# A change to a kernel

A Trainium2 kernel in raw Bass. Each change is traced through the code before it is run; then its result is given, and at the end why.

## The inputs

From the reference program:

~~~python
kernel_name = 'mk_metaformer_d1_conv_nchw128_r2_7d71d3'
_drawn_inputs = setup_inputs
def setup_inputs(seed: int=0):
    np.random.seed(seed)
    _w = jnp.asarray
    def _rec_inputs():
        import jax
        import jax.numpy as jnp
        _gk = jax.random.key(seed)
        x = 7.22e-05 + 1 * jax.random.normal(jax.random.fold_in(_gk, 1), (16, 64, 32, 32), jnp.float32)
        return x
    x = _rec_inputs()
    def _L0_conv_setup():
        import jax, jax.numpy as jnp
        import numpy as np
        from jax import lax
        def _conv2d_nchw(x, w, pad_h):
            return lax.conv_general_dilated(x, w, window_strides=(1, 1), padding=((pad_h, pad_h), (0, 0)), dimension_numbers=('NCHW', 'OIHW', 'NCHW'))
        key = jax.random.key(seed)
        ks = jax.random.split(key, 7)
        B, C, S, W = (16, 64, 32, 32)
        NH = 64
        return {'image': jax.random.normal(ks[0], (B, C, S, W), dtype=jnp.float32), 'w_itos': jax.random.normal(ks[1], (4 * NH, C, 3, 1), dtype=jnp.float32) * 0.05, 'b_itos': jax.random.normal(ks[2], (4 * NH,), dtype=jnp.float32) * 0.05, 'w_stos': jax.random.normal(ks[3], (4 * NH, NH, 3, 1), dtype=jnp.float32) * 0.05, 'b_stos': jax.random.normal(ks[4], (4 * NH,), dtype=jnp.float32) * 0.05, 'h0': jax.random.normal(ks[5], (NH, W, 1), dtype=jnp.float32), 'c0': jax.random.normal(ks[6], (NH, W, 1), dtype=jnp.float32)}
    _L0_conv_all = _L0_conv_setup()
    _L0_conv_in = {k: v for k, v in _L0_conv_all.items() if k in ('w_itos', 'b_itos', 'w_stos', 'b_stos', 'h0', 'c0')}
    del _L0_conv_all
    def _L0_ffn_setup():
        import jax, jax.numpy as jnp
        import numpy as np
        B, S, D, E, H, O, K = (256, 1024, 64, 32, 256, 64, 8)
        key = jax.random.key(seed)
        k0, k1, k2, k3 = jax.random.split(key, 4)
        x = jax.random.normal(k0, (B, S, D), dtype=jnp.float32)
        gate_w = jax.random.normal(k1, (E, D), dtype=jnp.float32) * (1.0 / np.sqrt(D))
        gate_b = jnp.zeros((E,), dtype=jnp.float32)
        weight1 = jax.random.uniform(k2, (E, D + 1, H), dtype=jnp.float32, minval=-1.0, maxval=1.0) * (1.0 / np.sqrt(D + 1))
        weight2 = jax.random.uniform(k3, (E, H + 1, O), dtype=jnp.float32, minval=-1.0, maxval=1.0) * (1.0 / np.sqrt(H + 1))
        return {'x': x, 'gate_w': gate_w, 'gate_b': gate_b, 'weight1': weight1, 'weight2': weight2}
    _L0_ffn_all = _L0_ffn_setup()
    _L0_ffn_in = {k: v for k, v in _L0_ffn_all.items() if k in ('gate_w', 'gate_b', 'weight1', 'weight2')}
    del _L0_ffn_all
    return {'x': x, 'L0_conv_w_itos': _L0_conv_in['w_itos'], 'L0_conv_b_itos': _L0_conv_in['b_itos'], 'L0_conv_w_stos': _L0_conv_in['w_stos'], 'L0_conv_b_stos': _L0_conv_in['b_stos'], 'L0_conv_h0': _L0_conv_in['h0'], 'L0_conv_c0': _L0_conv_in['c0'], 'L0_ffn_gate_w': _L0_ffn_in['gate_w'], 'L0_ffn_gate_b': _L0_ffn_in['gate_b'], 'L0_ffn_weight1': _L0_ffn_in['weight1'], 'L0_ffn_weight2': _L0_ffn_in['weight2']}
def setup_inputs(seed=0):
    import zlib
    import numpy as np
    out = dict(_drawn_inputs(seed))
    spreads = {'L0_ffn_gate_b': (0.0, 0.1)}
    factors = {'L0_conv_b_stos': 3.137,
     'L0_ffn_gate_w': 8.0,
     'L0_ffn_weight1': 8.0,
     'L0_ffn_weight2': 8.0}
    for name, (base, spread) in spreads.items():
        noise = np.random.default_rng([zlib.crc32(name.encode()), seed]).standard_normal(out[name].shape)
        drawn = base * np.exp(spread * noise) if base else spread * noise
        out[name] = jnp.asarray(drawn.astype(out[name].dtype))
    for name, factor in factors.items():
        out[name] = (out[name] * factor).astype(out[name].dtype)
    return out
~~~

## The kernel

This version passes the check below. Parts that the changes do not touch are left out, as marked.

~~~python
from contextlib import ExitStack
import concourse.bass as bass
from concourse import mybir
F32 = mybir.dt.float32
F16 = mybir.dt.float16
ACT = mybir.ActivationFunctionType
ALU = mybir.AluOpType
AX = mybir.AxisListType
B, C, S, W = 16, 64, 32, 32
E, K, H = 32, 8, 256
NB = B // 2
HALF_E = E // 2
COLS = NB * W
RT = 4
TOK = RT * W
NT = S // RT
NG = NB // 2
QUAD = 4
GATES = 4 * C
LAST = S - 1
GATE_ORDER = (3, 2, 0, 1)
O, F, I, G = range(4)
SWAPPED = (I, G)
PAD = W + 2
W_TAPS = ((1, 0), (1, 1), (1, 2), (0, 0), (0, 1))
N_TAPS = len(W_TAPS)
# ... lines 27 to 33 stand in the diff
X_LOADS = ((0, 1), (1, 2), (2, 4), (4, 8))
AHEAD = 3
def half(h):
    return slice(C * h, C * h + C)
def wait(eng, sem, value):
    if value > 0:
        eng.wait_ge(sem, value)
def metaformer(nc, x, w_itos, b_itos, w_stos, b_stos, h0, c0, gate_w, gate_b, w1, w2, out, scratch0, scratch1):
    ctx = ExitStack()
    with ctx:
        def sb(name, shape, dt=F32):
            return ctx.enter_context(nc.sbuf_tensor(name, shape, dt))
        def sem(name):
            return ctx.enter_context(nc.semaphore(name))
        ident = sb("ident", [128, 128])
# ... lines 49 to 54 left out
        bias = sb("bias", [128, 4])
# ... lines 56 to 58 left out
        gbias = sb("gbias", [128, 1])
        pow_exp = sb("pow_exp", [128, B])
# ... lines 61 to 64 left out
        xc = sb("xc", [128, NB, NT, TOK])
        st0 = sb("st0", [128, 2, B, BN])
        v0 = sb("v0", [128, 4, B])
# ... lines 68 to 72 left out
        x_split = sb("x_split", [128, 2, 2, RT * COLS], F16)
        x_hi, x_lo = ([x_split[:, p, m, :].rearrange("p (s c) -> p s c", s=RT) for p in range(2)] for m in range(2))
        h_hi = [sb(f"h_hi{p}", [128, NB, PAD], F16) for p in range(2)]
        h_lo = [sb(f"h_lo{p}", [128, NB, PAD], F16) for p in range(2)]
        sg_i = sb("sg_i", [128, COLS])
        h32 = sb("h32", [128, 2, COLS])
        cell = sb("cell", [128, 2, COLS])
        ig = sb("ig", [128, COLS])
        xtok = sb("xtok", [128, NT, B, C])
        st1 = sb("st1", [128, B, BN])
        v1 = sb("v1", [128, 4, B])
# ... lines 84 to 90 stand in the diff
        top_e = sb("top_e", [128, NG, K])
        gb_max = sb("gb_max", [128, NG])
        gb_sub = sb("gb_sub", [128, NG])
        esum = sb("esum", [128, NG])
# ... lines 95 to 102 stand in the diff
        hid = xtok[:, 0:2, :, :].rearrange("p a b c -> p (a b c)").rearrange("p (q h) -> p q h", h=H)
        hid_t = rb_xr[:, :, :].rearrange("p a (q k j) -> p (a q) k j", k=2, j=128)
# ... lines 105 to 122 stand in the diff
        HT_BANKS = psum[2:4] + psum[6:8]
        O_BANKS, OT_BANKS, OB_BANK = psum[0:2], psum[4:6], psum[0]
        Y_BANKS = psum[6:8] + psum[2:4] + [psum[1]] + psum[4:6] + [psum[0]]
        def ps_weights(n):
            return psum[W_BANKS[n]][:, GATES * (n % 2 if n < 2 else (n - 3) % 2 if n > 2 else 0):][:, 0:GATES]
        s_const = sem("s_const")
# ... lines 129 to 135 stand in the diff
        s_gate_kept = sem("s_gate_kept")
        s_raw_logits = sem("s_raw_logits")
        s_rsum = sem("s_rsum")
# ... lines 139 to 146 left out
        s_table = sem("s_table")
# ... lines 148 to 153 left out
        s_x_var = sem("s_x_var")
# ... lines 155 to 165 left out
        s_sg_o = sem("s_sg_o")
# ... lines 167 to 169 left out
        s_h32 = sem("s_h32")
        s_h_hi = sem("s_h_hi")
        s_h_lo = sem("s_h_lo")
        s_cell = sem("s_cell")
        s_fc = sem("s_fc")
        s_ig = sem("s_ig")
        s_x1 = sem("s_x1")
        s_x1_turned = sem("s_x1_turned")
        s_xtok = sem("s_xtok")
        s_x1_stats = sem("s_x1_stats")
        s_x1_var = sem("s_x1_var")
        s_r1 = sem("s_r1")
        s_xtok_scaled = sem("s_xtok_scaled")
        s_r1_spread = sem("s_r1_spread")
        s_r1_turned = sem("s_r1_turned")
        s_r1_kept = sem("s_r1_kept")
        s_r1_stored = sem("s_r1_stored")
# ... lines 187 to 194 stand in the diff
        s_exp = sem("s_exp")
        s_unpicked = sem("s_unpicked")
        s_pick = [sem(f"s_pick{g}") for g in range(NG)]
# ... lines 198 to 204 left out
        s_gelu = sem("s_gelu")
        s_hid_turned = sem("s_hid_turned")
        s_hid_t = sem("s_hid_t")
# ... lines 208 to 214 stand in the diff
        s_o_img_kept = sem("s_o_img_kept")
        s_out = [sem(f"s_out{p}") for p in range(YS)]
        x_cm = x.rearrange("(a b) c s w -> a c b (s w)", a=2)
        out_cm = out.rearrange("(a b) c s w -> a c b (s w)", a=2)
        block = ctx.enter_context(nc.Block())
        @block.sync
        def _(q):
# ... lines 222 to 254 left out
            for h in range(2):
                for n, b in enumerate((b_itos, b_stos)):
                    q.dma_start(b_rows[:, n, half(h)], b.rearrange("(g c) -> g c", c=C)).then_inc(s_bias_in, DMA)
            load_x(2)
            q.wait_ge(s_gate_zeroed, 1)
            for h in range(2):
                q.dma_start(gw_rows[E * h:E * h + E, C * h:C * h + C], gate_w).then_inc(s_gate_w_in, DMA)
            for k in range(QUAD):
                q.dma_start(gbias[E * k:E * k + E, :], gate_b.unsqueeze(1)).then_inc(s_gate_w_in, DMA)
            q.dma_start(b2_rows[:, :], w2[:, H, :]).then_inc(s_gate_w_in, DMA)
            spread_r0(1)
            load_x(3)
            for t in range(NT):
                if t + 2 < NT:
                    spread_r0(t + 2)
                if t > 0:
                    spread_r1(t - 1)
                if t == NT - 3:
                    for k in range(2):
# ... lines 274 to 285 stand in the diff
            p.memset(ident[:, :], 0.0).then_inc(s_const, 1)
            p.wait_ge(s_const, 1)
            p.affine_select(out=ident[:, :], in_=ident[:, :], compare_op=ALU.not_equal, fill=1.0,
                            base=0, pattern=[[-1, 128]], channel_multiplier=1).then_inc(s_const, 1)
            p.memset(pow_exp[:, :], -0.5).then_inc(s_const, 1)
            for par in range(2):
                p.memset(h_hi[par][:, :, :], 0.0).then_inc(s_const, 1)
                p.memset(h_lo[par][:, :, :], 0.0).then_inc(s_const, 1)
            p.memset(x_hi[1][:, RT - 1, :], 0.0).then_inc(s_const, 1)
# ... lines 295 to 304 stand in the diff
            def scale_rows(u, k):
                p.wait_ge(s_rb_in, 2 * DMA * u)
                p.wait_ge(s_x_lo, 2 * u + k - 1)
                toks = slice(2 * W * k, 2 * W * k + 2 * W)
                p.tensor_tensor(xr[:, 2 * k:2 * k + 2, :, :], xc[:, :, u, toks].rearrange("p b (s w) -> p s b w", w=W),
                                rb[:, :, toks].rearrange("p b (s w) -> p s b w", w=W), ALU.mult).then_inc(s_xr, 1)
            def lo_of_x(u, k):
                p.wait_ge(s_x_hi, 2 * u + k + 1)
                rows = slice(2 * k, 2 * k + 2)
                p.tensor_tensor(x_lo[u % 2][:, rows, :], xr[:, rows, :, :].rearrange("p s b w -> p s (b w)"),
                                x_hi[u % 2][:, rows, :], ALU.subtract).then_inc(s_x_lo, 1)
            def rsqrt0(u):
# ... lines 317 to 321 left out
                p.tensor_tensor(r0[:, u % 2, :], v0[:, 3, :], pow_exp[:, :], ALU.pow).then_inc(s_r0, 1)
            def rsqrt1(u):
                p.wait_ge(s_x1_var, 4 * u + 4)
                wait(p, s_r1_turned, u - 1)
                p.tensor_tensor(r1[:, u % 2, :], v1[:, 3, :], pow_exp[:, :], ALU.pow).then_inc(s_r1, 1)
            def scale_tokens(u, k):
                p.wait_ge(s_r1, u + 1)
                p.wait_ge(s_xtok, 2 * u + 2)
# ... lines 330 to 339 stand in the diff
            p.tensor_tensor(b_rows[:, 0, :], b_rows[:, 0, :], b_rows[:, 1, :], ALU.add).then_inc(s_bias_sum, 1)
            p.wait_ge(s_bias_sum, 1)
            rsqrt0(1)
# ... lines 343 to 347 left out
            for t in range(NT):
# ... lines 349 to 353 left out
                residual(t, 1)
                if t + 1 < NT:
                    scale_rows(t + 1, 1)
                residual(t, 2)
                if t + 1 < NT:
# ... lines 359 to 377 stand in the diff
                for k in range(2):
                    a.wait_ge(s_x0_turned, k + 1)
                    a.activation(x_hi[0][:, :, 4 * W * k:4 * W * k + 4 * W].rearrange("p s (b w) -> p s b w", w=W),
                                 ps_t[k][:, :].rearrange("p (b s w) -> p s b w", s=RT, w=W), ACT.Copy) \
                        .then_inc(s_x_hi, 1)
            def hi_of_x(u, k):
                a.wait_ge(s_xr, 2 * (u - 1) + k + 1)
                rows = slice(2 * k, 2 * k + 2)
                a.activation(x_hi[u % 2][:, rows, :], xr[:, rows, :, :].rearrange("p s b w -> p s (b w)"), ACT.Copy) \
                    .then_inc(s_x_hi, 1)
            def hi_part(slot, par):
                a.activation(h_hi[par][:, :, 1:W + 1], h32[:, slot, :].rearrange("p (b w) -> p b w", w=W), ACT.Copy) \
                    .then_inc(s_h_hi, 1)
            def step(n):
                par = n % 2
# ... lines 393 to 398 stand in the diff
                a.activation(sg_i[:, :], pre[I][:, 0:COLS], ACT.Sigmoid, bias=bias[:, 0:1]).then_inc(s_sg_i, 1)
                a.wait_ge(s_h32, n + 1)
                hi_part(par, 1 - par)
                a.wait_ge(s_pre[F], n + 1)
                a.activation(pre[F][:, 0:COLS], pre[F][:, 0:COLS], ACT.Sigmoid, bias=bias[:, 2:3]).then_inc(s_sg_f, 1)
                a.wait_ge(s_pre[G], n + 1)
                a.activation(pre[G][:, 0:COLS], pre[G][:, 0:COLS], ACT.Tanh, bias=bias[:, 1:2]).then_inc(s_th_g, 1)
# ... lines 406 to 410 left out
            def keep_r0t(u):
                a.wait_ge(s_r0_turned, u)
                wait(a, s_r0_stored, DMA * (u - 2))
                a.activation(r0t[:, u % 2, :], ps_r[0:B, 0:TOK], ACT.Copy).then_inc(s_r0_kept, 1)
            def keep_r1t(u):
                a.wait_ge(s_r1_turned, u + 1)
                wait(a, s_r1_stored, DMA * u)
# ... lines 418 to 427 stand in the diff
                for d in range(2):
                    a.activation(w_stack[:, :, n, half(d)], w_rows[:, :, 1, tap:3 * C:3], ACT.Copy) \
                        .then_inc(s_h_weights, 1)
            def hi_of_weights(n):
                a.wait_ge(s_w_turned, W_READY[n])
                a.activation(w_hi[:, n, :], ps_weights(n), ACT.Copy).then_inc(s_w_hi, 1)
            for n in H_TAPS:
                hi_of_weights(n)
            a.wait_ge(s_init_in, 4 * DMA)
            a.wait_ge(s_const, 7)
# ... lines 438 to 445 left out
            for t in range(NT):
                step(RT * t)
                if t > 0:
                    keep_tokens(t - 1)
                step(RT * t + 1)
                if t + 2 < NT:
                    keep_r0t(t + 2)
                if t + 1 < NT:
                    hi_of_x(t + 1, 0)
# ... lines 455 to 469 stand in the diff
                    .then_inc(s_exp, 1)
                a.activation(top_e[:, g, :], top[:, g, :], ACT.Exp, bias=gb_sub[:, g:g + 1]).then_inc(s_exp, 1)
            def keep_picks(g):
                if g > 1:
                    a.wait_ge(s_pooled, g - 1)
                for k in range(2):
# ... lines 476 to 489 stand in the diff
                experts = slice(HALF_E * m, HALF_E * m + HALF_E)
                a.activation(pool_t[0:C, experts, 0:B],
                             PT_BANK[0:C, :].rearrange("p (i e) -> p e i", e=E)[:, experts, :], ACT.Copy) \
                    .then_inc(s_pool_t, 1)
            for k in range(4):
                a.wait_ge(s_hidden, k + 1)
                a.activation(hid[:, 2 * k:2 * k + 2, :].rearrange("p q h -> p (q h)"), HID_BANKS[k][:, :], ACT.Gelu) \
                    .then_inc(s_gelu, 1)
            for m in range(2):
                a.wait_ge(s_o_img, m + 1)
                a.activation(o_img[:, 4 * C * m:4 * C * m + 4 * C], O_BANKS[m][:, 0:4 * C], ACT.Copy) \
                    .then_inc(s_o_img_kept, 1)
        @block.vector
        def _(v):
            def variances(st, var, s_var, done, eps):
# ... lines 505 to 514 stand in the diff
                v.wait_ge(s_x_turned, 2 * u + k + 1)
                for b in range(a, z):
                    ins = v.bn_stats(st0[:, u % 2, 8 * k + b, :], banks[k][:, C * b:C * b + C])
                if z == 8:
                    ins.then_inc(s_x_stats, 1)
# ... lines 520 to 526 stand in the diff
                    v.tensor_tensor(xtok[:, 0, 8 * k:8 * k + 8, :], ps_t[k][:, :].rearrange("p (b c) -> p b c", c=C),
                                    r0[:, 0, 8 * k:8 * k + 8].unsqueeze(2).to_broadcast([128, 8, C]), ALU.mult) \
                        .then_inc(s_x0_scaled, 1)
            def lo_of_x0():
                for k in range(2):
                    v.wait_ge(s_x_hi, k + 1)
                    cols = slice(4 * W * k, 4 * W * k + 4 * W)
                    v.tensor_tensor(x_lo[0][:, :, cols].rearrange("p s (b w) -> p s b w", w=W),
# ... lines 535 to 541 left out
            def new_state(n):
                par = n % 2
                v.wait_ge(s_sg_o, n + 1)
                wait(v, s_cell, n)
                wait(v, s_x1, n - 1)
                v.tensor_tensor(h32[:, par, :], cell[:, par, :], pre[O][:, 0:COLS], ALU.mult).then_inc(s_h32, 1)
            def new_cell(n):
# ... lines 549 to 558 left out
                v.tensor_tensor(cell[:, 1 - par, :], pre[F][:, 0:COLS], ig[:, :], ALU.add).then_inc(s_cell, 1)
            def best_early(g):
                v.wait_ge(s_scaled_logits, EARLY)
                v.max(cands[:, g, 0:K], lg[:, g, 0:EARLY, :].rearrange("p t k -> p (t k)")).then_inc(s_early, 1)
            def stats1(u, a, b):
                v.wait_ge(s_xtok, 2 * u + 2)
                for k in range(a, b):
                    ins = v.bn_stats(st1[:, k, :], xtok[:, u, k, :])
                if b == B:
                    ins.then_inc(s_x1_stats, 1)
# ... lines 569 to 583 stand in the diff
                variances0(u)
                if u == 0:
                    scale_tokens0()
            v.wait_ge(s_conv_w_in, 4 * DMA)
            for m in range(2):
                v.tensor_reduce(w_mean[:, m, :], w_rows[:, m, 0, :].rearrange("p (c k) -> p k c", k=3)[:, 0:2, :],
                                AX.X, ALU.add).then_inc(s_x_weights, 1)
            v.wait_ge(s_x_weights, 2)
            v.tensor_scalar(w_mean[:, :, :], w_mean[:, :, :], 1.0 / C, None, ALU.mult).then_inc(s_x_weights, 1)
# ... lines 593 to 624 left out
            def between(t, i):
                u = t + AHEAD
                if i == 0 and 0 < t and u - 1 < NT:
                    variances0(u - 1)
                if i == 1 and t > 0:
                    stats1(t - 1, 8, 12)
                if i == 2 and t > 0:
                    variances1(t - 1, t)
                if i == 3 and u < NT:
                    stats0(u, ps_t, 1, 0, 4)
            def after(t, i):
                u = t + AHEAD
                if i == 0 and t == 0:
                    center_gate()
                if i == 2 and t == 0:
                    keep_gate()
                if i == 0 and t > 0:
                    stats1(t - 1, 0, 8)
                if i == 1 and t > 0:
                    stats1(t - 1, 12, 16)
                if i == 1 and t > 1:
# ... lines 646 to 684 stand in the diff
                v.reciprocal(rsum[:, g:g + 1], esum[:, g:g + 1]).then_inc(s_rsum, 1)
            def keep_picked(g):
# ... lines 687 to 709 stand in the diff
                    .then_inc(s_centered, 1)
                v.wait_ge(s_centered, 3 * g + 1)
                v.tensor_reduce(pmean[:, g:g + 1], pooled[:, g, :], AX.X, ALU.add).then_inc(s_centered, 1)
                v.wait_ge(s_centered, 3 * g + 2)
                v.scalar_tensor_tensor(pooled[:, g, :], pmean[:, g:g + 1].to_broadcast([128, C]), -1.0 / C,
                                       pooled[:, g, :], ALU.mult, ALU.add).then_inc(s_centered, 1)
# ... lines 716 to 719 left out
            for m in range(2):
                v.wait_ge(s_o_turned, m + 1)
                experts = slice(HALF_E * m, HALF_E * m + HALF_E)
                v.tensor_tensor(o_t[:, :, experts].rearrange("p i (q j) -> p i q j", j=QUAD),
                                OT_BANKS[m][0:C, :].rearrange("p (q j i) -> p i q j", q=4, j=QUAD)[:, 0:B, :, :],
# ... lines 725 to 749 stand in the diff
                return pe.transpose(out_, in_, ident[0:rows, 0:rows])
            def products(gates, passes, first, s_done=None):
                for m, (w, tap, data) in enumerate(passes):
                    for gate in gates:
                        for h in range(2):
                            to = half(1 - h) if gate in SWAPPED else half(h)
                            ins = pe.matmul(pre[gate][to, 0:COLS], w[half(h), tap, C * GATE_ORDER[gate]:][:, 0:C],
# ... lines 757 to 772 left out
            def state(n, gates):
# ... lines 774 to 777 left out
                pe.wait_ge(s_h_lo, n + 1)
                products(gates, [(w_hi, tap, h_lo[par][:, :, tap:tap + W]) for tap in H_TAPS],
                         first=False, s_done=s_pre)
            def turn_in(banks, image):
                for k in range(2):
                    for b in range(4):
                        ins = turn(banks[k][:, 128 * b:128 * b + 128], image(4 * k + b), 128)
                    ins.then_inc(s_x_turned, 1)
            def turn_r0(u):
# ... lines 787 to 793 stand in the diff
                    for b in range(4):
                        ins = turn(ps_t[k][:, 128 * b:128 * b + 128], xc[:, 4 * k + b, u, :], 128)
                    ins.then_inc(s_x1_turned, 1)
            def logits(u):
                if u < NT - 1:
                    wait(pe, s_scaled_logits, u)
                else:
                    pe.wait_ge(s_raw_logits, 1)
                for j in range(2):
                    ins = pe.matmul(ps_lg[C * j:C * j + C, :], gw[:, :], xc[:, j::2, u, :], start=True, stop=True)
                ins.then_inc(s_logits, 1)
# ... lines 805 to 807 left out
            def between(t, i):
                if i == 0 and t > 0:
                    turn_x1(t - 1)
                if i == 1 and t == 0:
                    pe.wait_ge(s_gate_centered, 4)
                    turn(ps_lg[:, 256:256 + 2 * E], gw_rows[:, :], 2 * E)
                    turn(ps_lg[0:C, 384:384 + E], b2_rows[:, :], E).then_inc(s_gate_turned, 1)
                if i == 1 and t + 2 < NT:
                    if t < 2:
                        pe.wait_ge(s_r0_kept, t + 1)
                    else:
                        pe.wait_ge(s_r1_kept, t - 1)
# ... lines 820 to 825 stand in the diff
                    if t + AHEAD == X_LOADS[3][0]:
                        pe.wait_ge(s_x[3], 2 * DMA)
# ... lines 828 to 834 stand in the diff
                        pe.wait_ge(s_r1_kept, t - 1)
                    turn_r1(t - 1)
            pe.wait_ge(s_const, 2)
            pe.wait_ge(s_x[0], 2 * DMA)
            turn_in(ps_t, lambda b: xc[:, b, 0, :])
            pe.wait_ge(s_x[1], 2 * DMA)
            turn_in(psum[6:8], lambda b: xc[:, b, 1, :])
            def turn_weights(n):
                for m in range(2):
                    ins = turn(ps_weights(n)[:, 128 * m:128 * m + 128], w_stack[:, m, n, :], 128)
# ... lines 845 to 848 left out
            for k in range(2):
                pe.wait_ge(s_x0_scaled, k + 1)
                for b in range(4):
                    ins = turn(ps_t[k][:, 128 * b:128 * b + 128],
# ... lines 853 to 867 left out
            for n in range(LAST):
                state(n, (O, I))
                if n > 0:
                    pe.wait_ge(s_cell, n)
                rows_of_x(n, (F, G))
                state(n, (F, G))
                between(n // RT, n % RT)
                pe.wait_ge(s_h32, n + 1)
# ... lines 876 to 896 stand in the diff
                        ins = turn(PICK_BANKS[2 * (g % 2) + k][:, 128 * m:128 * m + 128], lg[:, g, 4 * k + m, :], 128)
                    ins.then_inc(s_picks_turned, 1)
            def pool(g):
                pe.wait_ge(s_picks_kept, 2 * g + 2)
                pe.wait_ge(s_xtok_scaled, 2 * NT)
                for m in range(NT):
                    for k in range(QUAD):
                        ins = pe.matmul(POOL_BANKS[g][E * k:E * k + E, 0:C], pick_t[:, g % 2, m, E * k:E * k + E],
# ... lines 905 to 912 left out
            for g in range(NG):
                pe.wait_ge(s_centered, 3 * g + 3)
                ins = turn(PT_BANK[0:C, 128 * g:128 * g + 128], pooled[:, g, :], 128)
# ... lines 916 to 926 left out
            for k in range(4):
                pe.wait_ge(s_gelu, k + 1)
                for m in range(4):
                    ins = turn(HT_BANKS[k][:, 128 * m:128 * m + 128],
                               hid[:, 2 * k + m // 2, 128 * (m % 2):128 * (m % 2) + 128], 128)
                ins.then_inc(s_hid_turned, 1)
            for q in range(E // QUAD):
                if q % 2 == 0:
                    pe.wait_ge(s_hid_t, q // 2 + 1)
                for k in range(2):
                    for j in range(QUAD):
                        ins = pe.matmul(O_BANKS[q // 4][E * j:E * j + E, C * (q % 4):C * (q % 4) + C],
                                        hid_t[:, q, k, E * j:E * j + E], w2s[:, k, QUAD * q + j, :],
                                        start=q % 4 + k == 0, stop=q % 4 == 3 and k == 1)
                if q % 4 == 3:
                    ins.then_inc(s_o_img, 1)
            for m in range(2):
                pe.wait_ge(s_o_img_kept, m + 1)
                for q in range(4):
                    ins = turn(OT_BANKS[m][0:C, 128 * q:128 * q + 128], o_img[:, C * (4 * m + q):][:, 0:C], 128)
                ins.then_inc(s_o_turned, 1)
            pe.wait_ge(s_o_t, 2)
            for g in range(NG):
# ... lines 950 to 971 stand in the diff
    import numpy as np
    import concourse.bacc as bacc
# ... lines 974 to 986 left out
~~~

## The check

Each version is built for the chip and then run in the instruction-level simulator with its race detector on. The run must end, and the outputs must be finite and agree with the reference within bounds. A version can fail by a data race, a semaphore race, a deadlock, NaN or inf, wrong values, a read of memory that it has not written, or a refusal by the build. The simulator fills memory that was never written with NaN and refuses most reads of bytes that still belong to an earlier tile.

## Change 1, to the kernel above

~~~diff
--- before.py
+++ after.py
@@ -27,7 +27,8 @@
 H_TAPS, X_TAPS = range(3), range(3, 5)
 ROW_ABOVE, ROW_HERE = 3, 4
 EPS_CONV, EPS_FFN = 1e-6, 1e-5
-EARLY = 6
+EARLY = 5
+BEST_EARLY = ((6, 2), (6, 3), (7, 2))
 YS = 4
 DMA = 16
 BN = 6
@@ -84,7 +85,7 @@
         r1 = sb("r1", [128, 2, B])
         r1t = sb("r1t", [B, TOK])
         rbf = sb("rbf", [128, NG, TOK])
-        lgr = sb("lgr", [128, NG, TOK])
+        lgr = sb("lgr", [128, 2, NG, TOK])
         lg = sb("lg", [128, NG, NT, TOK])
         cands = sb("cands", [128, NG, 2 * K])
         top = sb("top", [128, NG, K])
@@ -95,8 +96,6 @@
         rsum = sb("rsum", [128, NG])
         pooled = sb("pooled", [128, NG, C])
         pmean = sb("pmean", [128, NG])
-        mask = sb("mask", [128, QUAD])
-        rmask = sb("rmask", [128, NG, QUAD])
         tail_room = sb("tail_room", [128, YS * NT * TOK])
         unpicked = [tail_room[:, NT * TOK * g:NT * TOK * g + NT * TOK] for g in range(NG)]
         y = tail_room[:, :].rearrange("p (a k) -> p a k", a=YS)
@@ -105,18 +104,16 @@
         pick_t = rb_xr[:, :, :].rearrange("p a (t e) -> p a t e", e=128)
         pool_t = w_stack[0:C + 1, :, :, :].rearrange("p a n k -> p (a n k)")[:, 0:2 * B * E] \
             .rearrange("p (e i) -> p e i", e=E)
-        lgr_last = h32[:, :, :].rearrange("p a (g t) -> p (a g) t", t=TOK)
         o_img = h32[:, :, :].rearrange("p a k -> p (a k)")
-        o_t = lgr[0:C, :, :].rearrange("p g (i e) -> p (g i) e", e=E)
-        o_blk = x_split[:, 0, :, :].rearrange("p m k -> p (m k)").bitcast(F32) \
-            .rearrange("p (g q c) -> p g q c", g=NG, q=QUAD)
+        o_t = lgr[0:C, 0, :, :].rearrange("p g (i e) -> p (g i) e", e=E)
+        o_n = x_split[:, 0, 0, 0:2 * NG * C].bitcast(F32).rearrange("p (g c) -> p g c", c=C)
         psum = [ctx.enter_context(nc.psum_tensor(f"ps{i}", [128, 512], F32)) for i in range(8)]
         pre = psum[0:4]
         ps_t = psum[4:6]
         ps_lg, ps_r = psum[6], psum[7]
         W_BANKS, W_READY = (0, 0, 1, 2, 2), (2, 2, 3, 5, 5)
         PICK_BANKS = psum[4:6] + psum[0:2]
-        RB_BANKS = psum[0], psum[1], psum[3], psum[7]
+        RB_BANKS = psum[1], psum[3], psum[7], psum[0]
         POOL_BANKS = psum[2], psum[6], psum[3], psum[7]
         PT_BANK = psum[4]
         HID_BANKS = psum[0:2] + psum[4:6]
@@ -129,7 +126,6 @@
         s_pool_room = sem("s_pool_room")
         s_conv_w_in = sem("s_conv_w_in")
         s_gate_w_in = sem("s_gate_w_in")
-        s_mask = sem("s_mask")
         s_bias_kept = sem("s_bias_kept")
         s_gate_centered = sem("s_gate_centered")
         s_gate_turned = sem("s_gate_turned")
@@ -187,8 +183,11 @@
         s_rbf_in = sem("s_rbf_in")
         s_logits = sem("s_logits")
         s_scaled_logits = sem("s_scaled_logits")
-        s_late_logits = sem("s_late_logits")
         s_last_logits = sem("s_last_logits")
+        s_last_h = sem("s_last_h")
+        s_last_x1 = sem("s_last_x1")
+        s_gelu_table = sem("s_gelu_table")
+        s_exp_table = sem("s_exp_table")
         s_early = sem("s_early")
         s_top = sem("s_top")
         s_sub = sem("s_sub")
@@ -208,7 +207,7 @@
         s_o_turned = sem("s_o_turned")
         s_o_t = sem("s_o_t")
         s_o_blocks = sem("s_o_blocks")
-        s_o_blk = sem("s_o_blk")
+        s_o_n = sem("s_o_n")
         s_y = sem("s_y")
         s_y_sum = sem("s_y_sum")
         s_o_img = sem("s_o_img")
@@ -274,12 +273,20 @@
                         q.dma_start(w2s[:, k, :, :], w2[:, 128 * k:128 * k + 128, :].rearrange("e k o -> k e o")) \
                             .then_inc(s_expert_w_in, DMA)
                     q.dma_start(w1s[:, :, :], w1.rearrange("e k h -> k e h")).then_inc(s_expert_w_in, DMA)
-            for b in range(NB):
-                q.wait_ge(s_y_sum, 2 * b + 2)
+            def store(b, n, cols):
+                q.wait_ge(s_y_sum, n)
                 for h in range(2):
-                    q.dma_start(out_cm[h, :, b, :], y[half(h), b % YS, :]).then_inc(s_out[b % YS], DMA)
+                    q.dma_start(out_cm[h, :, b, cols], y[half(h), b % YS, cols]).then_inc(s_out[b % YS], DMA)
+            for g in range(NG):
+                if g in (0, NG - 1):
+                    for k in range(2):
+                        for m in range(2):
+                            store(2 * g + m, 4 * g + 2 * k + m + 1, slice(512 * k, 512 * k + 512))
+                else:
+                    for m in range(2):
+                        store(2 * g + m, 4 * g + m + 3, slice(0, 1024))
             for p in range(YS):
-                q.wait_ge(s_out[p], 2 * DMA * NB // YS)
+                q.wait_ge(s_out[p], 2 * DMA * 3)
         @block.gpsimd
         def _(p):
             p.memset(gw_rows[:, :], 0.0).then_inc(s_gate_zeroed, 1)
@@ -295,10 +302,7 @@
             p.memset(x_lo[1][:, RT - 1, :], 0.0).then_inc(s_const, 1)
             def residual(t, i):
                 n = RT * t + i
-                if n < LAST:
-                    p.wait_ge(s_h_lo, n + 2)
-                else:
-                    p.wait_ge(s_h32, n + 1)
+                p.wait_ge(s_h_lo, n + 2)
                 here = xc[:, :, t, W * i:W * i + W]
                 p.tensor_tensor(here, here, h32[:, i % 2, :].rearrange("p (b w) -> p b w", w=W), ALU.add) \
                     .then_inc(s_x1, 1)
@@ -330,10 +334,6 @@
                 here = xtok[:, u, 8 * k:8 * k + 8, :]
                 p.tensor_tensor(here, here, r1[:, u % 2, 8 * k:8 * k + 8].unsqueeze(2).to_broadcast([128, 8, C]),
                                 ALU.mult).then_inc(s_xtok_scaled, 1)
-            def scale_logits(u):
-                p.wait_ge(s_raw_logits, 1)
-                p.wait_ge(s_rbf_in, QUAD * DMA * (u + 1))
-                p.tensor_tensor(lg[:, :, u, :], lgr[:, :, :], rbf[:, :, :], ALU.mult).then_inc(s_late_logits, 1)
             p.wait_ge(s_const, 3)
             rsqrt0(0)
             p.wait_ge(s_bias_in, 4 * DMA)
@@ -359,19 +359,23 @@
                     lo_of_x(t + 1, 0)
                 if t > 0:
                     rsqrt1(t - 1)
-                residual(t, 3)
                 if t + 1 < NT:
+                    residual(t, 3)
                     lo_of_x(t + 1, 1)
                 if t > 0:
                     scale_tokens(t - 1, 0)
                     scale_tokens(t - 1, 1)
-            rsqrt1(NT - 1)
-            scale_logits(NT - 2)
             for k in range(2):
+                p.wait_ge(s_x1_var, 4 * NT + 4 * k)
+                part = slice(8 * k, 8 * k + 8)
+                p.tensor_tensor(r1[:, (NT - 1) % 2, part], v1[:, 3, part], pow_exp[:, part], ALU.pow).then_inc(s_r1, 1)
+            for k in range(2):
+                p.wait_ge(s_r1, NT + k)
                 scale_tokens(NT - 1, k)
-            p.wait_ge(s_unpicked, NG)
-            tokens = lg[:, NG - 1, :, :].rearrange("p t k -> p (t k)")
-            p.tensor_tensor(tokens, tokens, unpicked[NG - 1], ALU.subtract).then_inc(s_pick[NG - 1], 1)
+            for g in range(2):
+                p.wait_ge(s_unpicked, g + 1)
+                tokens = lg[:, g, :, :].rearrange("p t k -> p (t k)")
+                p.tensor_tensor(tokens, tokens, unpicked[g], ALU.subtract).then_inc(s_pick[g], 1)
         @block.scalar
         def _(a):
             def hi_of_x0():
@@ -393,6 +397,7 @@
                 a.wait_ge(s_pre[O], n + 1)
                 a.activation(pre[O][:, 0:COLS], pre[O][:, 0:COLS], ACT.Sigmoid, bias=bias[:, 3:4]).then_inc(s_sg_o, 1)
                 if n == LAST:
+                    a.activation(pmean[:, :], pow_exp[:, 0:NG], ACT.Exp).then_inc(s_exp_table, 1)
                     return
                 a.wait_ge(s_pre[I], n + 1)
                 wait(a, s_ig, 2 * n)
@@ -418,10 +423,10 @@
                 a.activation(r1t[:, :], ps_r[0:B, 0:TOK], ACT.Copy).then_inc(s_r1_kept, 1)
             def keep_logits(u):
                 a.wait_ge(s_logits, u + 1)
-                a.activation(lgr[:, :, :].rearrange("p g t -> p (g t)"), ps_lg[:, :], ACT.Copy) \
+                a.activation(lgr[:, u % 2, :, :].rearrange("p g t -> p (g t)"), ps_lg[:, :], ACT.Copy) \
                     .then_inc(s_raw_logits, 1)
-            a.wait_ge(s_mask, QUAD * QUAD)
-            a.activation(pmean[:, :], mask[:, :], ACT.Sigmoid).then_inc(s_table, 1)
+            a.wait_ge(s_const, 3)
+            a.activation(pmean[:, :], pow_exp[:, 0:NG], ACT.Sigmoid).then_inc(s_table, 1)
             a.wait_ge(s_conv_w_in, 4 * DMA)
             for n in H_TAPS:
                 tap = W_TAPS[n][1]
@@ -455,15 +460,20 @@
                 step(RT * t + 2)
                 if t + 1 < NT:
                     hi_of_x(t + 1, 1)
+                else:
+                    keep_logits(NT - 2)
                 step(RT * t + 3)
-                if t > 0:
+                if 0 < t < NT - 1:
                     keep_r1t(t - 1)
-            keep_logits(NT - 2)
+            keep_logits(NT - 1)
             a.wait_ge(s_x1_stats, NT + 1)
             keep_tokens(NT - 1)
-            a.wait_ge(s_logits, NT)
-            a.activation(lgr_last.rearrange("p g t -> p (g t)"), ps_lg[:, :], ACT.Copy).then_inc(s_raw_logits, 1)
             def exponentials(g):
+                a.wait_ge(s_top, 2 * g + 2)
+                a.activation(gb_max[:, g:g + 1], top[:, g, 0:1], ACT.Identity, bias=gbias[:, :]).then_inc(s_sub, 1)
+                a.wait_ge(s_sub, 2 * g + 1)
+                a.activation(gb_sub[:, g:g + 1], gb_max[:, g:g + 1], ACT.Identity, bias=gbias[:, :], scale=-1.0) \
+                    .then_inc(s_sub, 1)
                 a.wait_ge(s_sub, 2 * g + 2)
                 tokens = lg[:, g, :, :].rearrange("p t k -> p (t k)")
                 a.activation(tokens, tokens, ACT.Exp, bias=gb_sub[:, g:g + 1], accum_out=esum[:, g:g + 1]) \
@@ -476,14 +486,12 @@
                     a.wait_ge(s_picks_turned, 2 * g + k + 1)
                     a.activation(pick_t[:, g % 2, 4 * k:4 * k + 4, :].rearrange("p t e -> p (t e)"),
                                  PICK_BANKS[2 * (g % 2) + k][:, :], ACT.Copy).then_inc(s_picks_kept, 1)
-            exponentials(0)
-            exponentials(1)
-            keep_picks(0)
-            exponentials(2)
-            keep_picks(1)
-            exponentials(3)
-            keep_picks(2)
-            keep_picks(3)
+            for g in range(NG):
+                exponentials(g)
+            for g in range(NG):
+                keep_picks(g)
+            a.wait_ge(s_rsum, NG)
+            a.activation(gb_max[:, :], rsum[:, :], ACT.Gelu).then_inc(s_gelu_table, 1)
             a.wait_ge(s_pooled_turned, 1)
             a.wait_ge(s_pool_room, 2)
             for m in range(2):
@@ -505,10 +513,10 @@
                 v.tensor_tensor(var[:, 0, :], st[:, :, 1], st[:, :, 4], ALU.subtract).then_inc(s_var, 1)
                 v.scalar_tensor_tensor(var[:, 1, :], st[:, :, 2], C * eps, st[:, :, 5], ALU.add, ALU.add) \
                     .then_inc(s_var, 1)
-                v.wait_ge(s_var, 4 * done + 1)
+                v.wait_ge(s_var, done + 1)
                 v.scalar_tensor_tensor(var[:, 2, :], var[:, 0, :], 0.25, var[:, 0, :], ALU.mult, ALU.mult) \
                     .then_inc(s_var, 1)
-                v.wait_ge(s_var, 4 * done + 3)
+                v.wait_ge(s_var, done + 3)
                 v.scalar_tensor_tensor(var[:, 3, :], var[:, 1, :], 1.0 / C, var[:, 2, :], ALU.mult, ALU.add) \
                     .then_inc(s_var, 1)
             def stats0(u, banks, k, a=0, z=8):
@@ -520,7 +528,7 @@
             def variances0(u):
                 v.wait_ge(s_x_stats, 2 * u + 2)
                 wait(v, s_r0, u)
-                variances(st0[:, u % 2, :, :], v0, s_x_var, u, EPS_CONV)
+                variances(st0[:, u % 2, :, :], v0, s_x_var, 4 * u, EPS_CONV)
             def scale_tokens0():
                 v.wait_ge(s_r0, 1)
                 for k in range(2):
@@ -569,15 +577,12 @@
             def variances1(u, count):
                 v.wait_ge(s_x1_stats, count)
                 wait(v, s_r1, u)
-                variances(st1, v1, s_x1_var, u, EPS_FFN)
+                variances(st1, v1, s_x1_var, 4 * u, EPS_FFN)
             def scale_logits(u):
                 v.wait_ge(s_logits, u + 1)
                 v.wait_ge(s_rbf_in, QUAD * DMA * (u + 1))
                 v.tensor_tensor(lg[:, :, u, :], ps_lg[:, :].rearrange("p (g t) -> p g t", t=TOK), rbf[:, :, :],
                                 ALU.mult).then_inc(s_scaled_logits, 1)
-            for k in range(QUAD):
-                for q in range(QUAD):
-                    v.memset(mask[E * k:E * k + E, q:q + 1], float(k == q)).then_inc(s_mask, 1)
             for u, banks in ((0, ps_t), (1, psum[6:8])):
                 stats0(u, banks, 0)
                 stats0(u, banks, 1)
@@ -646,39 +651,47 @@
                     scale_logits(t - 2)
                 if i == 2 and u < NT:
                     stats0(u, ps_t, 0)
+                if (t, i) in BEST_EARLY:
+                    best_early(BEST_EARLY.index((t, i)))
                 if i == 3 and u < NT:
                     stats0(u, ps_t, 1, 4, 8)
             for t in range(NT):
                 for i in range(RT):
                     n = RT * t + i
-                    new_state(n)
-                    between(t, i)
                     if n < LAST:
+                        new_state(n)
+                        between(t, i)
                         lo_part(n, n % 2, 1 - n % 2)
                         new_cell(n)
-                    after(t, i)
+                        after(t, i)
+            v.wait_ge(s_sg_o, S)
+            v.wait_ge(s_cell, LAST)
+            v.tensor_tensor(pre[O][:, 0:COLS], cell[:, LAST % 2, :], pre[O][:, 0:COLS], ALU.mult).then_inc(s_last_h, 1)
+            v.wait_ge(s_last_h, 1)
+            here = xc[:, :, NT - 1, W * (RT - 1):W * RT]
+            v.tensor_tensor(here, here, pre[O][:, 0:COLS].rearrange("p (b w) -> p b w", w=W), ALU.add) \
+                .then_inc(s_last_x1, 1)
+            best_early(NG - 1)
+            wait(v, s_r1, NT - 1)
             for k in range(2):
                 v.wait_ge(s_x1_turned, 2 * NT - 1 + k)
                 for b in range(8):
                     ins = v.bn_stats(st1[:, 8 * k + b, :], ps_t[k][:, C * b:C * b + C])
                 ins.then_inc(s_x1_stats, 1)
-            variances1(NT - 1, NT + 1)
-            for g in range(NG):
-                best_early(g)
+                v.wait_ge(s_x1_stats, NT + k)
+                part = slice(8 * k, 8 * k + 8)
+                variances(st1[:, part, :], v1[:, :, part], s_x1_var, 4 * (NT - 1 + k), EPS_FFN)
             def tokens(g):
                 return lg[:, g, :, :].rearrange("p t k -> p (t k)")
             def best(g):
                 v.wait_ge(s_r1_spread, g + 1)
-                v.tensor_tensor(lg[:, g, NT - 1, :], lgr_last[:, g, :], RB_BANKS[g][:, 0:TOK], ALU.mult) \
+                v.tensor_tensor(lg[:, g, NT - 2:NT, :], lgr[:, :, g, :],
+                                RB_BANKS[g][:, 0:2 * TOK].rearrange("p (m t) -> p m t", t=TOK), ALU.mult) \
                     .then_inc(s_last_logits, 1)
                 v.wait_ge(s_last_logits, g + 1)
                 v.max(cands[:, g, K:2 * K], lg[:, g, EARLY:NT, :].rearrange("p t k -> p (t k)")).then_inc(s_top, 1)
                 v.wait_ge(s_top, 2 * g + 1)
                 v.max(top[:, g, :], cands[:, g, :]).then_inc(s_top, 1)
-                v.wait_ge(s_top, 2 * g + 2)
-                v.tensor_tensor(gb_max[:, g:g + 1], top[:, g, 0:1], gbias[:, :], ALU.add).then_inc(s_sub, 1)
-                v.wait_ge(s_sub, 2 * g + 1)
-                v.tensor_tensor(gb_sub[:, g:g + 1], gbias[:, :], gb_max[:, g:g + 1], ALU.subtract).then_inc(s_sub, 1)
             def pick(g):
                 v.wait_ge(s_exp, 2 * g + 2)
                 v.match_replace(unpicked[g], top_e[:, g, :], tokens(g), 0.0).then_inc(s_unpicked, 1)
@@ -687,23 +700,19 @@
                 v.wait_ge(s_unpicked, g + 1)
                 v.tensor_tensor(tokens(g), tokens(g), unpicked[g], ALU.subtract).then_inc(s_pick[g], 1)
             v.wait_ge(s_raw_logits, 2)
-            v.wait_ge(s_late_logits, 1)
+            v.wait_ge(s_scaled_logits, NT - 2)
             v.wait_ge(s_early, NG)
             best(0)
             best(1)
+            best(2)
             pick(0)
-            keep_picked(0)
             pick(1)
-            keep_picked(1)
-            best(2)
             best(3)
             pick(2)
+            pick(3)
             keep_picked(2)
-            pick(3)
+            keep_picked(3)
             v.wait_ge(s_rsum, NG)
-            v.wait_ge(s_mask, QUAD * QUAD)
-            v.tensor_tensor(rmask[:, :, :], rsum[:, :].unsqueeze(2).to_broadcast([128, NG, QUAD]),
-                            mask[:, :].unsqueeze(1).to_broadcast([128, NG, QUAD]), ALU.mult).then_inc(s_rsum, 1)
             for g in range(NG):
                 v.wait_ge(s_pooled, g + 1)
                 v.tensor_scalar(pooled[:, g, :], POOL_BANKS[g][:, 0:C], rsum[:, g:g + 1], None, ALU.mult) \
@@ -725,25 +734,17 @@
                                 b2[:, experts].rearrange("p (q j) -> p q j", j=QUAD).unsqueeze(1)
                                 .to_broadcast([C, B, 4, QUAD]), ALU.add).then_inc(s_o_t, 1)
             v.wait_ge(s_o_blocks, 1)
-            v.wait_ge(s_rsum, NG + 1)
-            for g, a, b in ((0, 0, 2), (0, 2, QUAD), (1, 0, QUAD), (2, 0, QUAD), (3, 0, QUAD)):
-                v.tensor_tensor(o_blk[:, g, a:b, :], OB_BANK[:, C * g:C * g + C].unsqueeze(1)
-                                .to_broadcast([128, b - a, C]),
-                                rmask[:, g, a:b].unsqueeze(2).to_broadcast([128, b - a, C]), ALU.mult) \
-                    .then_inc(s_o_blk, 1)
+            for a, z in ((0, 1), (1, NG)):
+                v.tensor_tensor(o_n[:, a:z, :], OB_BANK[:, C * a:C * z].rearrange("p (g c) -> p g c", c=C),
+                                rsum[:, a:z].unsqueeze(2).to_broadcast([128, z - a, C]), ALU.mult).then_inc(s_o_n, 1)
             for n in range(2 * NB):
-                b, k = n // 2, n % 2
+                g, k, m = n // 4, n // 2 % 2, n % 2
+                b = 2 * g + m
                 if b >= YS and k == 0:
-                    v.wait_ge(s_out[b % YS], 2 * DMA * (b // YS))
-                pieces = 2 if n == 2 * NB - 1 else 1
-                for m in range(pieces):
-                    v.wait_ge(s_y, n + m + 1)
-                    size = 512 // pieces
-                    cols = slice(size * m, size * m + size)
-                    ins = v.tensor_tensor(y[:, b % YS, 512 * k:512 * k + 512][:, cols], Y_BANKS[(n + m) % 8][:, cols],
-                                          xc[:, b, 4 * k:4 * k + 4, :].rearrange("p t k -> p (t k)")[:, cols],
-                                          ALU.add)
-                ins.then_inc(s_y_sum, 1)
+                    v.wait_ge(s_out[b % YS], 2 * DMA * (2 if b < YS + 2 and g == 2 else 1))
+                v.wait_ge(s_y, n + 1)
+                v.tensor_tensor(y[:, b % YS, 512 * k:512 * k + 512], Y_BANKS[n % 8][:, :],
+                                xc[:, b, 4 * k:4 * k + 4, :].rearrange("p t k -> p (t k)"), ALU.add).then_inc(s_y_sum, 1)
         @block.tensor
         def _(pe):
             def turn(out_, in_, rows):
@@ -787,7 +788,9 @@
                 pe.wait_ge(s_r0, u + 1)
                 turn(ps_r[0:B, 0:TOK], r0[:, u % 2, :], 128).then_inc(s_r0_turned, 1)
             def turn_x1(u):
-                pe.wait_ge(s_x1, RT * (u + 1))
+                pe.wait_ge(s_x1, min(RT * (u + 1), LAST))
+                if u == NT - 1:
+                    pe.wait_ge(s_last_x1, 1)
                 wait(pe, s_xtok, 2 * u)
                 for k in range(2):
                     pe.wait_ge(s_x_stats, min(2 * (u + AHEAD) + k + 1, 2 * NT))
@@ -820,6 +823,8 @@
                     turn_r0(t + 2)
                 if i == 1 and t > 1:
                     logits(t - 2)
+                if i == 2 and t == NT - 1:
+                    logits(NT - 2)
                 if i == 2 and t + AHEAD < NT:
                     wait(pe, s_xtok, 2 * t)
                     pe.wait_ge(s_x_stats, 2 * (t + AHEAD))
@@ -828,7 +833,7 @@
                     turn_in(ps_t, lambda b: xc[:, b, t + AHEAD, :])
                 if i == 3 and t == 0:
                     pe.wait_ge(s_gate_kept, 2)
-                if i == 3 and t > 0:
+                if i == 3 and 0 < t < NT - 1:
                     if t + 2 < NT:
                         pe.wait_ge(s_r0_kept, t + 2)
                     else:
@@ -876,21 +881,25 @@
                 pe.wait_ge(s_sg_i, n + 1)
                 rows_of_x(n + 1, (O, I) if n + 1 < LAST else (O,))
             state(LAST, (O,))
-            logits(NT - 2)
-            between(NT - 1, RT - 1)
             turn_x1(NT - 1)
             logits(NT - 1)
-            pe.wait_ge(s_r1_kept, NT - 1)
-            pe.wait_ge(s_r1, NT)
-            for g in range(NG):
+            def spread(g, u):
                 for q in range(QUAD):
                     c = QUAD * g + q
-                    ins = pe.matmul(RB_BANKS[g][E * q:E * q + E, 0:TOK],
-                                    r1[:, (NT - 1) % 2, c:c + 1].to_broadcast([128, E]), ident[:, :],
-                                    start=True, stop=True)
-                ins.then_inc(s_r1_spread, 1)
+                    ins = pe.matmul(RB_BANKS[g][E * q:E * q + E, TOK * (u % 2):TOK * (u % 2) + TOK],
+                                    r1[:, u % 2, c:c + 1].to_broadcast([128, E]), ident[:, :], start=True, stop=True)
+                return ins
+            pe.wait_ge(s_r1_kept, NT - 2)
+            pe.wait_ge(s_r1, NT - 1)
+            for g in range(NG):
+                spread(g, NT - 2)
+            for g in range(NG):
+                pe.wait_ge(s_r1, NT + g // 2)
+                spread(g, NT - 1).then_inc(s_r1_spread, 1)
             def turn_picks(g):
                 pe.wait_ge(s_pick[g], 1)
+                if g == 1:
+                    pe.wait_ge(s_last_logits, NG)
                 wait(pe, s_picks_kept, 2 * (g - 1))
                 for k in range(2):
                     for m in range(4):
@@ -950,22 +959,19 @@
                 ins = turn(OB_BANK[:, C * g:C * g + C],
                            o_t[:, QUAD * g:QUAD * g + QUAD, :].rearrange("p i e -> p (i e)"), C)
             ins.then_inc(s_o_blocks, 1)
-            for n in range(2 * NB):
-                b, k = n // 2, n % 2
-                g, j = b // 2, b % 2
-                if n in (0, 2):
-                    pe.wait_ge(s_o_blk, 1 if n == 0 else NG + 1)
-                if n >= 8 and k == 0:
+            for n in range(0, 2 * NB, 2):
+                g, k = n // 4, n // 2 % 2
+                if k == 0 and g < 2:
+                    pe.wait_ge(s_o_n, g + 1)
+                if n >= 8:
                     pe.wait_ge(s_y_sum, n - 6)
-                pieces = 2 if n == 2 * NB - 1 else 1
-                for m in range(pieces):
-                    size = 512 // pieces
-                    cols = slice(size * m, size * m + size)
-                    if m == 1:
-                        pe.wait_ge(s_y_sum, n - 6)
-                    pe.matmul(Y_BANKS[(n + m) % 8][:, cols], o_blk[:, g, 2 * j:2 * j + 2, :].rearrange("p h c -> p (h c)"),
-                              lg[:, g, 4 * k:4 * k + 4, :].rearrange("p t k -> p (t k)")[:, cols],
-                              start=True, stop=True).then_inc(s_y, 1)
+                for q in range(QUAD):
+                    m, h = q // 2, q % 2
+                    rows = slice(E * q, E * q + E)
+                    ins = pe.matmul(Y_BANKS[(n + m) % 8][half(h), :], o_n[rows, g, :],
+                                    lg[rows, g, 4 * k:4 * k + 4, :].rearrange("p t k -> p (t k)"), start=True, stop=True)
+                    if h == 1:
+                        ins.then_inc(s_y, 1)
 _INS = ["x", "L0_conv_w_itos", "L0_conv_b_itos", "L0_conv_w_stos", "L0_conv_b_stos", "L0_conv_h0", "L0_conv_c0",
         "L0_ffn_gate_w", "L0_ffn_gate_b", "L0_ffn_weight1", "L0_ffn_weight2"]
 def kernel(**inputs):
~~~

### Trace

1. Hunks in diff order.
- Constants: `EARLY` 6→5, new `BEST_EARLY`.
- Buffers: `lgr` gains a slot axis; `mask`, `rmask`, `lgr_last` and `o_blk` go; `o_n` comes in over `x_split`; `RB_BANKS` becomes psum 1, 3, 7, 0.
- Semaphores: `s_mask`, `s_late_logits`, `s_o_blk` go; `s_last_h`, `s_last_x1`, `s_gelu_table`, `s_exp_table`, `s_o_n` come.
- Sync: stores are split by `store`; the final `s_out` wait changes.
- GpSimd: `residual` loses its LAST branch; `scale_logits` goes; the last `r1` is made in two halves; picks 0 and 1 move here.
- Scalar: table preloads, `keep_logits` slots, `keep_r1t` now under `0 < t < NT - 1`, gate biases, exponentials all before picks.
- Vector: `best_early` moved, last state written in PSUM, last variances halved, `best` over two row tiles, `o_n`, new output loop.
- PE: `turn_x1` waits, `logits(NT - 2)` earlier, `turn_r1` under `0 < t < NT - 1`, `spread` for two tiles, output products with 32 contraction rows.

2. Constants: S=32, RT=4, so NT=8, LAST=31, NG=4, NB=8. `s_mask` was waited on by the first Scalar Sigmoid. It now waits for `s_const` 3: memset of `ident`, `affine_select`, memset of `pow_exp`. GpSimd chains the first two, but the cores are not a barrier between consecutive instructions. The semaphore's third increment could come from the first h_hi memset only if completions passed one another; each instruction completes after all cores have done their shares in order, so three increments mean `pow_exp` is written. Closed.

3. `EARLY`=5: `best_early` waits `s_scaled_logits` 5. `after(6, 1)` runs `scale_logits(4)`, the fifth, on the same queue ahead of (6, 2). Indices 0, 1, 2 run at (6,2), (6,3), (7,2), and `best_early(NG - 1)` follows the loop. `s_early` reaches 4. Closed.

4. Last residual: does GpSimd still get its waits? For t=7 it runs i=0,1,2 only; n=30 waits `s_h_lo` 32. The initial lo increment plus `lo_part` for n=0..30 gives 32. `s_x1` totals 31, and `turn_x1(7)` waits min(32, 31)=31 and then `s_last_x1`. The Vector add on `pre[O]` waits `s_sg_o` 32 and `s_cell` 31; the `xc` add waits `s_last_h`. Both are legal, with one PSUM input each. Closed.

5. `lgr` slots: `keep_logits(6)` writes slot 0 and `keep_logits(7)` slot 1. `logits(6)` on PE at `between(7, 2)` waits `s_scaled_logits` 6, which `scale_logits(5)` at `after(7, 1)` supplies. `logits(7)` waits `s_raw_logits` 1, given by `keep_logits(6)` after Scalar's step 30. Vector waits `s_raw_logits` 2 before `best(0)`. Closed.

6. Does removing the tile-6 turn leave anyone waiting on it? Before, Scalar's `if t > 0: keep_r1t(t - 1)` ran u=0..6 and PE's `between(7, 3)` ran `turn_r1(6)`. Now the guards are `if 0 < t < NT - 1:` on Scalar and `if i == 3 and 0 < t < NT - 1:` on PE, so t=1..6 and u=0..5. `keep_r1t` carries the increment `.then_inc(s_r1_kept, 1)`, so `s_r1_kept` ends at 6, and `s_r1_turned` at 6. PE's own wait is lowered to match: `pe.wait_ge(s_r1_kept, NT - 2)`, 6.

7. Consumers on Sync: the printed loop is `for t in range(NT):` with `if t > 0:` and `spread_r1(t - 1)`. The diff leaves these lines alone; its Sync hunk starts three lines further on. So t=1 calls u=0, t=4 calls u=3, and t=7 still calls `spread_r1(6)`. The body of `spread_r1` is left out and unchanged. What the printed lines fix about it: `keep_r1t(u)` waits `s_r1_stored` at DMA*u, so each call stores `r1t` once; `scale_logits(u)` waits `s_rbf_in` at QUAD*DMA*(u+1), so each call loads `rbf` four times.

8. Must `spread_r1(6)` wait for the seventh `r1t`? In the old code the removed GpSimd `scale_logits(NT - 2)` waited `s_rbf_in` at 7*QUAD*DMA and used tile 6's values, so call 6 had to follow the Scalar write of `keep_r1t(6)`. The single buffer `r1t` is written by Scalar and read by a DMA; the completion signal on that write is `s_r1_kept`. Call u therefore likely waits for `s_r1_kept` u+1. For u=0 this is 1, for u=5 it is 6, for u=6 it is 7. The exact line is not printed, yet the passing version needs that ordering.

9. Can another line supply a seventh `s_r1_kept`? The increment sits in `keep_r1t`, whose loop call stops at t=6; after the loop come `keep_logits`, `keep_tokens` and `exponentials`. The new PE `spread(g, NT - 2)` takes `r1` straight from SBUF and never touches `r1t`. The count stays at 6. Sync then holds at 7 for ever.

10. What stands behind it on Sync? `store` calls come after the loop, so none is issued. Vector's output loop reaches g=2 (`b >= YS`, k=0) and waits `s_out[0]` at 4*DMA, never given; PE stops at its `s_y_sum` wait soon after. The run does not end.

11. Could something break earlier? `spread(3, 6)` writes psum 0: PE has passed `s_last_x1`, which follows Vector's reads of `pre[O]`. psum 7 was `ps_r`: `s_r1_kept` 6 covers Scalar's last read. `spread` in columns 128..255 starts its own group after columns 0..127 is complete; per the Trainium skill on PSUM, clearing bits does not erase that data. The last `r1` halves overwrite slot 1, read by `turn_r1(5)`; PE's `turn_x1(7)` follows that turn and the statistics, `s_x1_var` and GpSimd follow it. Closed. Turns for g=1 use psum 0 and 1 after `s_last_logits` 4. Closed.

12. Store counts, if reached: slots 0,1 take two pairs at g=0 and one at g=2; slots 2,3 take one at g=1 and two at g=3. Three each, matching the final wait. The output pairs q=0,1 lie in different row tiles of one bank but write different quadrants; the Trainium skill on PSUM reports measured collisions within a bank × quadrant, so this is a possible concern only.

13. Weighing: the Sync call for u=6 has lost its producer on every schedule, and all output stores stand behind it. Nothing in steps 2 to 5 or 11 is met as an earlier fault. The only reserve is the unprinted body of `spread_r1`. The forecast is that the run stalls with Sync waiting on a count that stops at six.

Verdict before the run: it deadlocks (chance of passing: 9 in 100).

### Result

The version deadlocked.

~~~text
DeadlockException: Deadlock detected!
simulate(): machine quiescent with 5 timeline(s) still parked — deadlock:
  Core 0: SP is stuck at I-177 (EventSemaphore, just before kernel.py:237): s_r1_kept (Sem162) is 6 and must be >= 7. Everything found on this core that adds to it has run; ACT I-905 (Activation, kernel.py:423) is the last in program order.
  Core 0: DVE is stuck at I-2087 (EventSemaphore, just before kernel.py:746): s_out0 (Sem199) is 0 and must be >= 64. SP I-186 (DMACopy, kernel.py:279) would add 16, but comes 7 instructions after I-177, where SP is stuck; 5 more instructions would add to it.
  Core 0: ACT is stuck at I-6781 (EventSemaphore, just after kernel.py:508): barrier_Pool_Activation_PE_DVE_SP_release (Sem97) is 0 and must be >= 1. PL I-6790 (EventSemaphore) would add 4, but comes 1 instruction after I-6789, where PL is stuck.
  Core 0: PE is stuck at I-6783 (EventSemaphore, just after kernel.py:971): barrier_Pool_Activation_PE_DVE_SP_release (Sem97) is 0 and must be >= 1. PL I-6790 (EventSemaphore) would add 4, but comes 1 instruction after I-6789, where PL is stuck.
  Core 0: PL is stuck at I-6789 (EventSemaphore, just after kernel.py:378): barrier_Pool_Activation_PE_DVE_SP_gather (Sem96) is 2 and must be >= 4. DVE I-6784 (Drain, just after kernel.py:746) would add 1, but comes 13 instructions after I-2087, where DVE is stuck; 1 more instruction would add to it.
~~~

## Trying a fix

Steps 7 to 9 found this fault: SP is parked at `s_r1_kept` 6 where 7 is needed, and ACT's last increment at kernel.py:423 has run. Sync's `spread_r1` guard must match the two narrowed guards, because tile 6 no longer uses `r1t` or `rbf`.

~~~diff
--- before.py
+++ after.py
@@ -267,5 +267,5 @@
                 if t + 2 < NT:
                     spread_r0(t + 2)
-                if t > 0:
+                if 0 < t < NT - 1:
                     spread_r1(t - 1)
                 if t == NT - 3:
~~~

Sync now makes calls 0 to 5, matching six kept tiles. Vector's highest `s_rbf_in` wait, in `scale_logits(5)`, needs six loads, so no consumer loses its count. The stores then run, and their `s_out` totals of three pairs per slot agree. The remaining risk is a fault the stall hid: a race in the new tail. The printed orderings appear sound. Chance of passing: 80 in 100.

The patched version passed the check.

The run confirms that bounding Sync's call ends the stall and that the stores complete; it was not run on a chip. This cures the fault and gives up only the call for tile 6, whose store of `r1t` and loads of `rbf` no longer have a reader. Restoring the seventh turn and copy on PE and Scalar would likely serve too, but would take back that part of the change. The forecast's "needs six loads" is short: `QUAD * DMA * (u + 1)` at u = 5 counts 24 DMAs, from six calls.

## Why change 1 failed

A wait above the total of all increments on its semaphore never ends; this comes from the code and the message. Before the change, Scalar's `keep_r1t`, PE's `turn_r1` and Sync's `spread_r1` all ran for t = 1 to 7, so seven increments met seven calls. Tile 6's scales now reach the logits through `spread(g, NT - 2)`, which reads `r1` directly. A chip would hang too (not run).

The trace in hindsight. The forecast was right. Steps 6 to 9 decided it; the wait in the left-out body of `spread_r1` was inferred, and the message confirms it. Step 10 is right about the `s_out[0]` wait but false in "PE stops at its `s_y_sum` wait soon after". The last PE wait is `n - 6` = 8 at n = 14. Vector issues n = 0 to 7 before it parks at n = 8, which gives `s_y_sum` 8, so PE finishes; the message has it at the end barrier. Step 4 calls the Vector instruction on `pre[O]` an add; the code has `ALU.mult`, which leaves the waits it lists unchanged. The run of the patched version found no fault in the possible collision of step 12, which settles nothing about the chip.

To carry over. When a change shortens the loop that produces a semaphore's increments, recount every queue's waits on that semaphore, including calls in loops that the diff does not touch.
